# Decayed-neighbour graph layer: preamble order on the vector engine, sequencer waits ahead of DMAs, and the final combine

A Trainium2 kernel in raw Bass, reviewed for correctness before it was run.

## The reference

~~~python
import numpy as np
import jax
import jax.numpy as jnp
def _softmax(x, axis=-1):
    return jax.nn.softmax(x, axis=axis)
def _gelu(x):
    return jax.nn.gelu(x, approximate=True)
def _silu(x):
    return jax.nn.silu(x)
def _sigmoid(x):
    return jax.nn.sigmoid(x)
def _layernorm(x, axis=-1, eps=1e-5):
    m = jnp.mean(x, axis=axis, keepdims=True)
    v = jnp.var(x, axis=axis, keepdims=True)
    return (x - m) / jnp.sqrt(v + eps)
def _scatter_add(tgt, idx, src, axis=0):
    return tgt.at[idx].add(src)
def _segment_sum(src, seg, n):
    return jax.ops.segment_sum(src, seg, n)
kernel_name = 'mk_adj_preln_d1_adj_64_278616'
def setup_inputs(seed: int = 0):
    np.random.seed(seed)
    _w = jnp.asarray
    def _rec_inputs():
        import jax
        import jax.numpy as jnp
        _gk = jax.random.key(seed)
        x = -9.806e-05 + 1 * jax.random.normal(jax.random.fold_in(_gk, 1), (4096, 64), jnp.float32)
        _a = jax.random.bernoulli(jax.random.fold_in(_gk, 2), 0.000976562, (4096, 4096))
        _af = _a.astype(jnp.float32)
        adj = _af
        return x, adj
    x, adj = _rec_inputs()
    def _L0_gnn_setup():
        import jax, jax.numpy as jnp
        import numpy as np
        N, D_IN, D_OUT = (8192, 64, 64)
        MAX_NEIGH = 100
        DECAY = 0.5
        key = jax.random.key(seed)
        k1, k2, k3, k4 = jax.random.split(key, 4)
        stdv = 1.0 / np.sqrt(D_OUT)
        inputs = {'input': jax.random.normal(k1, (N, D_IN), dtype=jnp.float32), 'adj': jax.random.randint(k2, (N, N), 0, 2).astype(jnp.float32), 'weight': jax.random.uniform(k3, (D_IN, D_OUT), minval=-stdv, maxval=stdv, dtype=jnp.float32), 'bias': jax.random.uniform(k4, (D_OUT,), minval=-stdv, maxval=stdv, dtype=jnp.float32)}
        return inputs
    _L0_gnn_all = _L0_gnn_setup()
    _L0_gnn_in = {k: v for k, v in _L0_gnn_all.items() if k in ('weight', 'bias', )}
    del _L0_gnn_all
    return {
        "x": x,
        "adj": adj,
        "L0_gnn_weight": _L0_gnn_in["weight"],
        "L0_gnn_bias": _L0_gnn_in["bias"],
    }
def reference(x, adj, L0_gnn_weight, L0_gnn_bias):
    import jax
    import jax.numpy as jnp
    def _L0_gnn_ref(input, adj, weight, bias):
        import jax, jax.numpy as jnp
        import numpy as np
        N, D_IN, D_OUT = (8192, 64, 64)
        MAX_NEIGH = 100
        DECAY = 0.5
        support = input @ weight
        mask = (adj != 0).astype(support.dtype)
        rank = jnp.cumsum(mask, axis=1)
        deg = rank[:, -1:]
        k = jnp.minimum(deg, float(MAX_NEIGH))
        pos = rank - (deg - k)
        w = mask * jnp.where(pos > 0, DECAY ** (k - pos), 0.0)
        out = w @ support + bias
        return out
    h = jnp.maximum(_layernorm(x, axis=-1), 0.0)
    x = x + _L0_gnn_ref(h, adj, L0_gnn_weight, L0_gnn_bias)
    return x
_drawn_inputs = setup_inputs
def setup_inputs(seed=0):
    import zlib
    import numpy as np
    out = dict(_drawn_inputs(seed))
    spreads = {}
    factors = {}
    for name, (base, spread) in spreads.items():
        noise = np.random.default_rng([zlib.crc32(name.encode()), seed]).standard_normal(out[name].shape)
        drawn = base * np.exp(spread * noise) if base else spread * noise
        out[name] = jnp.asarray(drawn.astype(out[name].dtype))
    for name, factor in factors.items():
        out[name] = (out[name] * factor).astype(out[name].dtype)
    return out
~~~

## The kernel before

This version deadlocked:

~~~text
DeadlockException: Deadlock detected!
simulate(): machine quiescent with 56 timeline(s) still parked — deadlock:
  core 0 I-168: parked on SemWait { wait: SyncWait { sync_type: semaphore, id: 122, ant_name: Some("out_ready"), wait_mode: sem_ge_reg, wait_value: None, wait_reg: Some("Pool_tmp_165") }, receive_overhead_ns: 8 }
  core 0 I-208: parked on SemWait { wait: SyncWait { sync_type: semaphore, id: 111, ant_name: Some("sup_product"), wait_mode: sem_ge_imm, wait_value: Some(3), wait_reg: None }, receive_overhead_ns: 8 }
  core 0 I-210: parked on DeviceAcquire { device: Engine { engine: Activation, component: WAIT_STAGE }, role: OTHER, parts: DeviceParts { mask: 65535, mode: 0 } }
  core 0 I-212: parked on DeviceAcquire { device: Engine { engine: Activation, component: WAIT_STAGE }, role: OTHER, parts: DeviceParts { mask: 65535, mode: 0 } }
  core 0 I-214: parked on DeviceAcquire { device: Engine { engine: Activation, component: WAIT_STAGE }, role: OTHER, parts: DeviceParts { mask: 65535, mode: 0 } }
  core 0 I-216: parked on DeviceAcquire { device: Engine { engine: Activation, component: WAIT_STAGE }, role: OTHER, parts: DeviceParts { mask: 65535, mode: 0 } }
  core 0 I-360: parked on SemWait { wait: SyncWait { sync_type: semaphore, id: 115, ant_name: Some("tr_done"), wait_mode: sem_ge_imm, wait_value: Some(2), wait_reg: None }, receive_overhead_ns: 7 }
[cut]
~~~

~~~python
from contextlib import ExitStack
import concourse.bass as bass
from concourse import mybir
from concourse.alu_op_type import AluOpType as ALU
P = 128
MAX_NEIGH = 100
EPS = 1e-5
PARTS = 3
def decayed_neighbour_layer(nc, x, adj, weight, bias, out):
    F32, BF16, I16 = mybir.dt.float32, mybir.dt.bfloat16, mybir.dt.int16
    ACT = mybir.ActivationFunctionType
    X = mybir.AxisListType.X
    N, D = x.shape
    BLOCKS = N // P
    TILES = 8
    GROUPS = 2
    GT = TILES // GROUPS
    GR = GT * P
    ROWS = TILES * P
    SUPERS = N // ROWS
    CB = 4
    CC = CB * P
    CHUNKS = BLOCKS // CB
    LB = 8
    LOOPS = BLOCKS // LB
    LEAD = 5
    W3 = PARTS * D
    ONE = 1 << 7
    SHIFT = 127 - MAX_NEIGH
    QB = BLOCKS // 4
    ctx = ExitStack()
    with ctx:
        def sb(name, shape, dt):
            return ctx.enter_context(nc.sbuf_tensor(name, shape, dt))
        def sem(name):
            return ctx.enter_context(nc.semaphore(name))
        adj_sb = sb("adj_sb", [P, 2, TILES, CC], F32)
        nat = sb("nat", [P, 2, TILES, CC], BF16)
        mask_t = sb("mask_t", [P, 2, GROUPS, GR, 2], BF16)
        wts = sb("wts", [P, 2, ROWS], BF16)
        sp = sb("sp", [P, BLOCKS, W3], BF16)
        x_sb = sb("x_sb", [P, BLOCKS, D], F32)
        xb = sb("xb", [P, BLOCKS * D], F32)
        xc = sb("xc", [P, BLOCKS, D], F32)
        h = sb("h", [P, BLOCKS, D], F32)
        h_t = sb("h_t", [D, BLOCKS, P], F32)
        sup = sb("sup", [P, BLOCKS, D], F32)
        red = sb("red", [P, TILES, D], F32)
        out_sb = sb("out_sb", [P, BLOCKS * D], F32)
        stat = sb("stat", [P, 8, BLOCKS], F32)
        bias_sb = sb("bias_sb", [P, D], F32)
        w_sb = sb("w_sb", [D, D], F32)
        ident = sb("ident", [P, P], F32)
        cnt_w = sb("cnt_w", [P, P], BF16)
        car_w = sb("car_w", [P, P], BF16)
        tr_ps = ctx.enter_context(nc.psum_tensor("tr_ps", [P, GROUPS, 512], F32))
        cnt_ps = ctx.enter_context(nc.psum_tensor("cnt_ps", [P, GROUPS, 512], F32))
        acc_ps = ctx.enter_context(nc.psum_tensor("acc_ps", [P, TILES // 2, 512], F32))
        x_landed = sem("x_landed")
        small_landed = sem("small_landed")
        adj_landed = [sem("adj_landed0"), sem("adj_landed1")]
        out_landed = sem("out_landed")
        const_step = sem("const_step")
        const_ready = sem("const_ready")
        pre_dve = sem("pre_dve")
        pre_act = sem("pre_act")
        h_transposed = sem("h_transposed")
        ht_ready = sem("ht_ready")
        sup_product = sem("sup_product")
        hi_ready = sem("hi_ready")
        parts_ready = sem("parts_ready")
        nat_ready = sem("nat_ready")
        tr_done = sem("tr_done")
        mask_ready = sem("mask_ready")
        counted = sem("counted")
        wts_ready = sem("wts_ready")
        carried = sem("carried")
        product_done = sem("product_done")
        acc_read = sem("acc_read")
        out_ready = sem("out_ready")
        block = ctx.enter_context(nc.Block())
        @block.sync
        def _(sp_):
            sp_.dma_start(x_sb[:], x.rearrange("(b p) d -> p b d", p=P)).then_inc(x_landed, 16)
            def load(row0, c):
                rows = adj[bass.ds(row0, ROWS), N - (c + 1) * CC:N - c * CC]
                sp_.dma_start(adj_sb[:, c % 2], rows.rearrange("(t p) c -> p t c", p=P)).then_inc(adj_landed[c % 2], 16)
            with sp_.Fori(0, SUPERS) as s:
                row0 = sp_.snap(s * ROWS)
                for c in range(CHUNKS):
                    sp_.wait_ge(nat_ready, s * (CHUNKS * 4) + c * 4)
                    sp_.drain()
                    load(row0, c)
            for i in range(2):
                sp_.wait_ge(adj_landed[i], 16 * SUPERS * CHUNKS // 2)
                sp_.sem_inc(adj_landed[i], 16)
        @block.gpsimd
        def _(pool):
            pool.dma_start(w_sb[:], weight).then_inc(small_landed, 16)
            pool.dma_start(bias_sb[:], bias.rearrange("(a d) -> a d", a=1).broadcast_to([P, D])).then_inc(small_landed, 16)
            pool.memset(ident[:], 0.0).then_inc(const_step, 1)
            pool.memset(cnt_w[:], -float(ONE)).then_inc(const_step, 1)
            pool.memset(car_w[:], 0.0).then_inc(const_step, 1)
            pool.wait_ge(const_step, 3)
            pool.affine_select(out=ident[:], in_=ident[:], compare_op=ALU.not_equal, fill=1.0, base=0,
                               pattern=[[-1, P]], channel_multiplier=1).then_inc(const_step, 1)
            pool.affine_select(out=cnt_w[:], in_=cnt_w[:], compare_op=ALU.is_gt, fill=0.0, base=0,
                               pattern=[[-1, P]], channel_multiplier=1).then_inc(const_step, 1)
            pool.affine_select(out=car_w[:], in_=car_w[:], compare_op=ALU.is_gt, fill=-float(ONE), base=0,
                               pattern=[[-1, P]], channel_multiplier=1).then_inc(const_step, 1)
            pool.wait_ge(const_step, 6)
            pool.affine_select(out=cnt_w[:], in_=cnt_w[:], compare_op=ALU.not_equal, fill=float(MAX_NEIGH * ONE), base=0,
                               pattern=[[-1, P]], channel_multiplier=1).then_inc(const_ready, 1)
            pool.affine_select(out=car_w[:], in_=car_w[:], compare_op=ALU.not_equal, fill=-float((MAX_NEIGH + 1) * ONE),
                               base=0, pattern=[[-1, P]], channel_multiplier=1).then_inc(const_ready, 1)
            with pool.Fori(0, SUPERS) as s:
                row0, col0 = pool.snap(s * ROWS), pool.snap(s * (TILES * D))
                pool.wait_ge(out_ready, s + 1)
                pool.drain()
                pool.dma_start(out[bass.ds(row0, ROWS), :].rearrange("(t p) d -> p t d", p=P),
                               out_sb[:, bass.ds(col0, TILES * D)].rearrange("p (t d) -> p t d", d=D)
                               ).then_inc(out_landed, 16)
            pool.wait_ge(out_landed, 16 * SUPERS)
        @block.scalar
        def _(act):
            act.wait_ge(pre_dve, 3)
            act.activation(h[:], xc[:], ACT.Square).then_inc(pre_act, 1)
            act.wait_ge(pre_dve, 5)
            act.activation(stat[:, 3], stat[:, 2], ACT.Sqrt).then_inc(pre_act, 1)
            for e in range(4):
                for i in range(2):
                    b0 = e * QB + i * 4
                    act.wait_ge(h_transposed, 2 * e + i + 1)
                    act.activation(h_t[:, b0:b0 + 4], acc_ps[0:D, i].rearrange("p (t r) -> p t r", r=P), ACT.Relu
                                   ).then_inc(ht_ready, 1)
                act.wait_ge(sup_product, e + 1)
                act.activation(sp[:, e * QB:(e + 1) * QB, 0:D], acc_ps[:, 2 + e % 2].rearrange("p (b d) -> p b d", d=D),
                               ACT.Copy, scale=float(2 ** SHIFT)).then_inc(hi_ready, 1)
            def encode(n0, t):
                for g in range(GROUPS):
                    act.wait_ge(counted, 2 * n0 + 2 * t + g + 1)
                    if g == 0:
                        act.wait_ge(product_done, n0 + t)
                    act.activation(wts[:, t % 2, g * GR:(g + 1) * GR].bitcast(I16), cnt_ps[:, g], ACT.Relu
                                   ).then_inc(wts_ready, 1)
            with act.Fori(0, SUPERS) as s:
                with act.Fori(0, LOOPS) as q:
                    for t in range(LB):
                        encode(s * BLOCKS + q * LB, t)
        @block.vector
        def _(dve):
            dve.sem_inc(nat_ready, 4)
            def natural(n0, t):
                k, i = t // 4, t % 4
                dve.wait_ge(adj_landed[k % 2], n0 * 2 + 16 * (k // 2 + 1))
                if k >= 1:
                    dve.wait_ge(tr_done, n0 + 4 * k - 4 + i // 2)
                src = adj_sb[:, k % 2, 2 * i:2 * i + 2].rearrange("p t (pr h w) -> p (t pr) h w", h=2, w=P)
                dst = nat[:, k % 2, 2 * i:2 * i + 2].rearrange("p t (pr w h) -> p (t pr) h w", h=2, w=P)
                dve.tensor_scalar(dst, src, 0.0, None, ALU.not_equal).then_inc(nat_ready, 1)
            def evacuate(n0, t):
                p, g = t // 2, t % 2
                dve.wait_ge(tr_done, n0 + t + 2)
                if p >= 1:
                    dve.wait_ge(carried, n0 * 2 + 4 * p - 4 + g)
                dve.tensor_copy(mask_t[:, p % 2, g], tr_ps[:, g].bitcast(BF16).rearrange("p (r h) -> p r h", h=2)
                                ).then_inc(mask_ready, 1)
            dve.wait_ge(x_landed, 16)
            dve.tensor_reduce(stat[:, 0], x_sb[:], X, ALU.add).then_inc(pre_dve, 1)
            dve.wait_ge(pre_dve, 1)
            dve.tensor_scalar(stat[:, 1], stat[:, 0], 1.0 / D, None, ALU.mult).then_inc(pre_dve, 1)
            dve.wait_ge(pre_dve, 2)
            dve.tensor_tensor(xc[:], x_sb[:], bcast(stat[:, 1], D), ALU.subtract).then_inc(pre_dve, 1)
            dve.wait_ge(pre_act, 1)
            dve.tensor_reduce(stat[:, 0], h[:], X, ALU.add).then_inc(pre_dve, 1)
            dve.wait_ge(pre_dve, 4)
            dve.tensor_scalar(stat[:, 2], stat[:, 0], 1.0 / D, EPS, ALU.mult, ALU.add).then_inc(pre_dve, 1)
            dve.wait_ge(pre_act, 2)
            dve.reciprocal(stat[:, 4], stat[:, 3]).then_inc(pre_dve, 1)
            dve.wait_ge(pre_dve, 6)
            dve.tensor_tensor(stat[:, 5], stat[:, 4], stat[:, 4], ALU.mult).then_inc(pre_dve, 1)
            dve.wait_ge(pre_dve, 7)
            dve.tensor_tensor(stat[:, 6], stat[:, 5], stat[:, 2], ALU.mult).then_inc(pre_dve, 1)
            dve.wait_ge(pre_dve, 8)
            dve.tensor_scalar(stat[:, 5], stat[:, 6], -0.5, 1.5, ALU.mult, ALU.add).then_inc(pre_dve, 1)
            dve.wait_ge(pre_dve, 9)
            dve.tensor_tensor(stat[:, 7], stat[:, 5], stat[:, 4], ALU.mult).then_inc(pre_dve, 1)
            dve.wait_ge(pre_dve, 10)
            dve.tensor_tensor(h[:], xc[:], bcast(stat[:, 7], D), ALU.mult).then_inc(pre_dve, 1)
            for t in range(LEAD):
                natural(0, t)
            for t in range(2):
                evacuate(0, t)
            dve.wait_ge(small_landed, 32)
            dve.tensor_tensor(xb[:].rearrange("p (b d) -> p b d", d=D), x_sb[:], bcast_mid(bias_sb[:], BLOCKS), ALU.add)
            for e in range(4):
                blk = slice(e * QB, (e + 1) * QB)
                dve.wait_ge(hi_ready, e + 1)
                dve.tensor_scalar(sup[:, blk], acc_ps[:, 2 + e % 2].rearrange("p (b d) -> p b d", d=D),
                                  float(2 ** SHIFT), None, ALU.mult).then_inc(parts_ready, 1)
                dve.wait_ge(parts_ready, 4 * e + 1)
                dve.tensor_tensor(sup[:, blk], sup[:, blk], sp[:, blk, 0:D], ALU.subtract).then_inc(parts_ready, 1)
                dve.wait_ge(parts_ready, 4 * e + 2)
                dve.tensor_copy(sp[:, blk, D:2 * D], sup[:, blk]).then_inc(parts_ready, 1)
                dve.wait_ge(parts_ready, 4 * e + 3)
                dve.tensor_tensor(sp[:, blk, 2 * D:W3], sup[:, blk], sp[:, blk, D:2 * D], ALU.subtract
                                  ).then_inc(parts_ready, 1)
            with dve.Fori(0, SUPERS) as s:
                with dve.Fori(0, LOOPS) as q:
                    for t in range(LB):
                        natural(s * BLOCKS + q * LB, t + LEAD)
                        evacuate(s * BLOCKS + q * LB, t + 2)
                cols = bass.ds(dve.snap(s * (TILES * D)), TILES * D)
                dve.wait_ge(product_done, s * BLOCKS + BLOCKS + 1)
                dve.wait_ge(out_ready, s)
                for a in range(TILES // 2):
                    dve.tensor_reduce(red[:, 2 * a:2 * a + 2],
                                      acc_ps[:, a, 0:2 * W3].rearrange("p (t k d) -> p t d k", t=2, d=D),
                                      X, ALU.add).then_inc(acc_read, 1)
                dve.wait_ge(acc_read, s * (TILES // 2) + TILES // 2)
                dve.scalar_tensor_tensor(out_sb[:, cols], red[:].rearrange("p t d -> p (t d)"), 2.0 ** -SHIFT,
                                         xb[:, cols], ALU.mult, ALU.add).then_inc(out_ready, 1)
        @block.tensor
        def _(pe):
            pe.sem_inc(tr_done, 1)
            pe.sem_inc(carried, 1)
            pe.sem_inc(product_done, 1)
            pe.wait_ge(pre_dve, 11)
            pe.wait_ge(const_ready, 2)
            pe.wait_ge(small_landed, 32)
            for e in range(4):
                for i in range(2):
                    if e:
                        pe.wait_ge(ht_ready, 2 * e + i - 1)
                    for t in range(4):
                        last = pe.transpose(acc_ps[0:D, i, t * P:(t + 1) * P], h[:, BLOCKS - 1 - (e * QB + i * 4 + t)], ident[:])
                    last.then_inc(h_transposed, 1)
                pe.wait_ge(ht_ready, 2 * e + 2)
                if e >= 2:
                    pe.wait_ge(hi_ready, e - 1)
                    pe.wait_ge(parts_ready, 4 * (e - 2) + 1)
                for t in range(QB):
                    last = pe.matmul(acc_ps[:, 2 + e % 2, t * D:(t + 1) * D], h_t[:, e * QB + t], w_sb[:],
                                     start=True, stop=True)
                last.then_inc(sup_product, 1)
            def transpose(n0, t):
                k, pr, g = t // 4, 1 - t // 2 % 2, t % 2
                pe.wait_ge(nat_ready, n0 + 4 * k + 2 * g + 6)
                if t >= 2:
                    pe.wait_ge(mask_ready, n0 + t - 1)
                for i in range(GT):
                    words = nat[:, k % 2, g * GT + i, pr * 2 * P:(pr + 1) * 2 * P].bitcast(F32)
                    last = pe.transpose(tr_ps[:, g, i * P:(i + 1) * P], words, ident[:])
                last.then_inc(tr_done, 1)
            def masks(t, g):
                return mask_t[:, t // 2 % 2, g, :, 1 - t % 2]
            def count(n0, t, first):
                for g in range(GROUPS):
                    pe.wait_ge(mask_ready, n0 + 2 * (t // 2) + g + 1)
                    pe.matmul(cnt_ps[:, g], cnt_w[:], masks(t, g), start=first, stop=True,
                              skip_group_check=True).then_inc(counted, 1)
            def carry(n0, t):
                for g in range(GROUPS):
                    pe.wait_ge(wts_ready, 2 * n0 + 2 * t + g + 1)
                    pe.matmul(cnt_ps[:, g], car_w[:], masks(t, g), start=False, stop=True,
                              skip_group_check=True).then_inc(carried, 1)
            def product(o, t, first):
                for i in range(TILES):
                    rhs = sp[:, o].rearrange("p a n -> p (a n)") if not isinstance(o, int) else sp[:, o]
                    last = pe.matmul(acc_ps[:, i // 2, (i % 2) * W3:(i % 2 + 1) * W3],
                                     wts[:, t % 2, i * P:(i + 1) * P], rhs,
                                     start=first and i % 2 == 0, stop=True, skip_group_check=True)
                last.then_inc(product_done, 1)
                return last
            for t in range(2):
                transpose(0, t)
            pe.wait_ge(parts_ready, 16)
            with pe.Fori(0, SUPERS) as s:
                for t in range(LB):
                    n0 = s * BLOCKS
                    count(n0, t, t == 0)
                    transpose(n0, t + 2)
                    if t == 1:
                        pe.wait_ge(acc_read, s * (TILES // 2))
                    if t:
                        product(t - 1, t - 1, t == 1)
                    carry(n0, t)
                with pe.Fori(1, LOOPS) as q:
                    n0 = s * BLOCKS + q * LB
                    for t in range(LB):
                        count(n0, t, False)
                        transpose(n0, t + 2)
                        product(bass.ds(q * LB + (t - 1), 1), t - 1, False)
                        carry(n0, t)
                product(BLOCKS - 1, BLOCKS - 1, False)
def bcast(ap, n):
    return ap.unsqueeze(2).broadcast_to([ap.shape[0], ap.shape[1], n])
def bcast_mid(ap, n):
    return ap.unsqueeze(1).broadcast_to([ap.shape[0], n, ap.shape[1]])
_INS = ["x", "adj", "L0_gnn_weight", "L0_gnn_bias"]
def kernel(**inputs):
    import numpy as np
    import concourse.bacc as bacc
    from concourse.bass_utils import run_bass_kernel_spmd as run
    nc = bacc.Bacc("TRN2", target_bir_lowering=False, num_devices=1)
    arrays, args = {}, []
    for name in _INS:
        a = np.ascontiguousarray(inputs[name])
        arrays[f"in_{name}"] = a
        args.append(nc.dram_tensor(f"in_{name}", a.shape, mybir.dt.from_np(a.dtype), kind="ExternalInput").ap())
    args.append(nc.dram_tensor("out_x", inputs["x"].shape, mybir.dt.float32, kind="ExternalOutput").ap())
    decayed_neighbour_layer(nc, *args)
    return run(nc, [arrays], core_ids=[0]).results[0]["out_x"]
~~~

## The change

The kernel computes x + w @ (relu(layernorm(x)) @ W) + bias, where w decays by half for each later neighbour in a row of adj. It walks column blocks from last to first, counts later neighbours on the tensor engine, and turns the count directly into bf16 exponent bits. This version does the first two mask evacuations after the support matrix has been split into its three bf16 parts. It holds the dynamic DMAs behind a wait on an unfused nop, and adds the reduced product straight to x + bias, because the weight and support scales already cancel.

~~~diff
--- before.py
+++ after.py
@@ -88,9 +88,9 @@
             with sp_.Fori(0, SUPERS) as s:
                 row0 = sp_.snap(s * ROWS)
                 for c in range(CHUNKS):
                     sp_.wait_ge(nat_ready, s * (CHUNKS * 4) + c * 4)
-                    sp_.drain()
+                    sp_.nop(nofuse=True)
                     load(row0, c)
             for i in range(2):
                 sp_.wait_ge(adj_landed[i], 16 * SUPERS * CHUNKS // 2)
                 sp_.sem_inc(adj_landed[i], 16)
@@ -115,9 +115,9 @@
                                base=0, pattern=[[-1, P]], channel_multiplier=1).then_inc(const_ready, 1)
             with pool.Fori(0, SUPERS) as s:
                 row0, col0 = pool.snap(s * ROWS), pool.snap(s * (TILES * D))
                 pool.wait_ge(out_ready, s + 1)
-                pool.drain()
+                pool.nop(nofuse=True)
                 pool.dma_start(out[bass.ds(row0, ROWS), :].rearrange("(t p) d -> p t d", p=P),
                                out_sb[:, bass.ds(col0, TILES * D)].rearrange("p (t d) -> p t d", d=D)
                                ).then_inc(out_landed, 16)
             pool.wait_ge(out_landed, 16 * SUPERS)
@@ -188,10 +188,8 @@
             dve.wait_ge(pre_dve, 10)
             dve.tensor_tensor(h[:], xc[:], bcast(stat[:, 7], D), ALU.mult).then_inc(pre_dve, 1)
             for t in range(LEAD):
                 natural(0, t)
-            for t in range(2):
-                evacuate(0, t)
             dve.wait_ge(small_landed, 32)
             dve.tensor_tensor(xb[:].rearrange("p (b d) -> p b d", d=D), x_sb[:], bcast_mid(bias_sb[:], BLOCKS), ALU.add)
             for e in range(4):
                 blk = slice(e * QB, (e + 1) * QB)
@@ -204,8 +202,10 @@
                 dve.tensor_copy(sp[:, blk, D:2 * D], sup[:, blk]).then_inc(parts_ready, 1)
                 dve.wait_ge(parts_ready, 4 * e + 3)
                 dve.tensor_tensor(sp[:, blk, 2 * D:W3], sup[:, blk], sp[:, blk, D:2 * D], ALU.subtract
                                   ).then_inc(parts_ready, 1)
+            for t in range(2):
+                evacuate(0, t)
             with dve.Fori(0, SUPERS) as s:
                 with dve.Fori(0, LOOPS) as q:
                     for t in range(LB):
                         natural(s * BLOCKS + q * LB, t + LEAD)
@@ -217,10 +217,10 @@
                     dve.tensor_reduce(red[:, 2 * a:2 * a + 2],
                                       acc_ps[:, a, 0:2 * W3].rearrange("p (t k d) -> p t d k", t=2, d=D),
                                       X, ALU.add).then_inc(acc_read, 1)
                 dve.wait_ge(acc_read, s * (TILES // 2) + TILES // 2)
-                dve.scalar_tensor_tensor(out_sb[:, cols], red[:].rearrange("p t d -> p (t d)"), 2.0 ** -SHIFT,
-                                         xb[:, cols], ALU.mult, ALU.add).then_inc(out_ready, 1)
+                dve.tensor_tensor(out_sb[:, cols], red[:].rearrange("p t d -> p (t d)"), xb[:, cols], ALU.add
+                                  ).then_inc(out_ready, 1)
         @block.tensor
         def _(pe):
             pe.sem_inc(tr_done, 1)
             pe.sem_inc(carried, 1)
~~~

## The check

The check is the build for the chip, then a run in the instruction-level simulator with its race detector on. The run must end, and the outputs must be finite and agree with the reference within bounds. The ways it can end:

A. it passes
B. a data race: two accesses to the same memory (SBUF, PSUM or DRAM) that nothing orders, a PSUM bank conflict among them
C. a semaphore race: a wait that different increments can meet, or an increment or clear that is not ordered with a wait and can change what the wait sees
D. deadlock or hang: instructions wait on each other for ever, whether the build finds the cycle, the simulator stops, or the run times out
E. NaN or inf turns up in an output or on the way
F. wrong values: finite, but they differ from the reference by more than the check allows
G. a read of memory that was never written or still holds another tile's data, or an access out of bounds
H. the build refuses the kernel: no space, an operand or instruction that the hardware rules do not allow, or a check of the builder such as low-precision accumulation
I. the chip stops the program with an error

## The review, before the run

**Old deadlock.** ACT was stuck on `sup_product` ≥ 3. PE needs `parts_ready` ≥ 1 before its e=2 matmuls, and DVE sat in `evacuate(0, 0)` waiting for a mask transpose that PE issues after all four e. DVE now finishes all 16 `parts_ready` increments first. PE's `transpose(0, 0..1)` stands before `pe.wait_ge(parts_ready, 16)` and needs only `nat_ready` 6 and 8. The five lead naturals bring that to 9. The cycle is gone.

**Scale removal.** Weight bits are (100 − later)·128, which as bf16 is 2^(−27−later). `sp` holds support·2^27, since SHIFT = 27. The product is already 2^(−later)·support, so plain `ALU.add` is right; the old extra 2^−27 was the error.

**nop for drain.** The nop carries the wait on the sequencer, and the DMA follows in program order. Load m waits for `nat_ready` ≥ 4m. With the initial 4, that means all naturals of chunk m−2 are done. The output DMA waits for `out_ready` ≥ s+1.

**Counts (global index t):**
- `adj_landed`: natural waits for 16·(K//2+1). Each semaphore has one load in flight, because load m needs natural m−2. The five overrun naturals (128..132) need 272; SP waits for 256, then adds 16.
- `nat` reuse: `n0 + 4 * k - 4 + i // 2` is exactly the last transpose of that group two chunks back, counting the initial 1.
- `tr_ps`: transpose t waits for `mask_ready` ≥ t−1, so evacuate t−2 is done. Evacuate t waits for `tr_done` ≥ t+2. Both sides total 130.
- `mask_t`: `carried` ≥ 4p−4+g is the carry of block 2p−3, the last reader.
- `wts`: `product_done` ≥ t means product t−2 is done. Product t−1 follows carry t−1, which waited for both halves.
- - `acc_ps`: DVE waits for `product_done` ≥ 32(s+1)+1, counting the initial 1; PE waits for `acc_read` ≥ 4s before the next first product.
- `red`: `dve.wait_ge(out_ready, s)` covers reuse, and `acc_read` covers the read.

**Progress.** PE trip t needs natural up to t+4 (DVE trip t−1) and evacuate up to t+1 (DVE trip t−1). DVE trip t needs transpose t+2 (PE trip t). At a super boundary DVE has reached natural 36 and evacuate 33, enough for PE to finish product 31 and then reach the `acc_read` wait.

**PSUM.** 2+2+4 banks. `cnt_ps[g]` is read by ACT between count and carry, ordered by `counted` and `wts_ready`. In the preamble, ACT reads banks 2/3 before DVE (`hi_ready`), and PE reuses them only after `hi_ready` and `parts_ready`. Banks 0/1 are guarded by `ht_ready`. For two tiles per `acc_ps` bank, start is set on the even tile only. By the Trainium skill's "PSUM — Partial Sum Buffer" page this clears the bits of the whole bank, so the odd tile overwrites and neither loses its sum.

**Layout.** Chunks, `pr`, `h` and `sp` all run in reverse block order. `cnt_w` is −128 for k>m and 12800 on the diagonal. `car_w` completes it to −128 everywhere; 100 and 101 times 128 are exact in bf16.

**Numerics and initialisation.** Reciprocal plus one Newton step for 1/sqrt; a three-part bf16 split of support; fp32 sums. Overrun naturals read bytes already loaded. Every `acc_ps` column reduced (0:384) is written.

**Least trust.** Two places. `xb` is written by a DVE op without an increment; later DVE ops that signal `parts_ready` and are waited on by DVE order it, given in-order completion. The fp32 transpose of packed bf16 pairs must keep words such as 0x00003F80, an fp32 subnormal; a flush would drop edges and give wrong values. The transpose should move data unchanged, so this is a residual doubt.

Chances: A 79%, B 6%, C 3%, D 3%, E 1%, F 5%, G 1%, H 2%, I 0%.

Forecast: A.

## The result

The version passed the check.

## Why

**The preamble.** In the version that deadlocked, the printed parked waits fit one cycle. In code order, DVE stood in `evacuate(0, 0)`, whose wait is `tr_done` ≥ 2, ahead of its `for e in range(4)` block. PE's `transpose(0, 0)` stands after PE's own `for e in range(4)` block, and inside that block, at e = 2, is `pe.wait_ge(parts_ready, 4 * (e - 2) + 1)`.

So DVE waited for a transpose behind PE's e loop, and PE waited for a `parts_ready` that DVE gives only after the evacuation. ACT, parked on `sup_product` ≥ 3, waited for PE. The printed list is cut before any PE line, so PE's place is read from the code.

The new order puts all 16 `parts_ready` increments first. PE then passes e = 2 (needs 1) and e = 3 (needs 5). It reaches its two lead transposes, which need `nat_ready` 6 and 8. The initial 4 and the five lead naturals give 9. Placed after only the first trip of DVE's e loop, the evacuations would still hang, because `parts_ready` would stop at 4 and e = 3 needs 5 (not run).

**The loops.** With blocks counted over the whole run, `evacuate` T waits for `tr_done` ≥ T + 2. With the initial 1, that is transpose T itself. `transpose` T waits for `mask_ready` ≥ T − 1, which is evacuation T − 2, the last reader of that `tr_ps` half. With the initial `pe.sem_inc(tr_done, 1)` left out, evacuation 1 would wait for transpose 2. That transpose stands on PE behind the count of block 0, whose second group waits for `mask_ready` ≥ 2, which is evacuation 1, so the run would deadlock at the first block (not run).

**The adjacency buffers.** Load m waits for `nat_ready` ≥ 4m, so the naturals of chunk m − 2 are done and each `adj_landed` semaphore has one load in flight. The overrun naturals need 272. Sixteen loads give 256, and `sp_.sem_inc(adj_landed[i], 16)` supplies the rest. Without it DVE would hang in the last trips (not run).

**The accumulators.** DVE reduces after `product_done` reaches 32(s + 1) + 1. PE overwrites after `acc_read` reaches 4s. In the first product, start is set on the even half of a bank only. A start on the odd half, issued after it, would clear the even half's bits, and the next product would overwrite the even half's partial sum.

**The scale.** A neighbour with L later neighbours gets bits (100 − L)·128, which as bf16 is 2^(−27−L). `sp` holds support times 2^27. The product is already support·2^(−L), so `ALU.add` is right. By the same arithmetic, the former factor `2.0 ** -SHIFT` would have nearly erased the neighbour term. That version never ended, so no run shows it.

**The subnormal words.** A pair with only the low mask set is 0x00003F80 as fp32. Flushing it would lose many edges. The run passed, so in the simulator the transpose keeps the bits.

**What is not settled.** Three things changed together, and none was run alone. No run shows whether the kernel would also pass with `drain()` kept in place of `nop(nofuse=True)`, nor what the nop adds beyond the wait before it. The order of the waits and the DMAs on each queue is in the code either way.

## On a chip

A simulator pass does not settle the fp32 transpose of packed bf16 pairs: the Trainium skill's page "TensorE: Matmul & The Clock Gate" describes a transpose as a matmul with the transpose mode on and does not say what happens to subnormal words. The write of `xb` carries no increment, but its reader comes many vector instructions later, and the page "VectorE: DVE Perf Modes" reports stale reads only between consecutive vector instructions, removed by one in between. Neither point was run on a chip.

## The review in hindsight

The review was right, and the deciding step was the preamble trace: "DVE now finishes all 16 `parts_ready` increments first", joined to the count that the lead transposes need `nat_ready` 6 and 8 against 9. That closed the known cycle with numbers, and the check at the super boundary looked for a second one.

It named the subnormal words and the unsignalled write of `xb` as the least trusted places. The run closes both for the simulator.

Two statements have no run behind them. "the old extra 2^−27 was the error" is right by the arithmetic of the code, though the earlier version deadlocked and never showed wrong values. The paragraph on the nop explains why the order holds without asking what the replaced `drain()` did, and no run separates the two. Neither affects the forecast.

## What to carry to other kernels

When engines hand work round in a preamble, write out each engine's waits in code order and check that no engine waits for something that stands behind another engine's wait on an increment that the first engine gives only after its own wait. After moving a block, recount the thresholds on both sides, with initial increments and overrun trips. When a scale is put into two factors, multiply them through to the output before keeping or dropping a final correction, since a version that deadlocks tests no values.
